# A change to a kernel

A Trainium2 kernel in raw Bass. Each change is traced through the code before it is run; then its result is given, and at the end why.

## The inputs

The reference program's inputs, by name, type and shape:

~~~text
x: float32 [2048, 64]
adj: int32 [2048, 2048]
L0_gnn_W: float32 [64, 64]
L0_gnn_a: float32 [128, 1]
L1_gnn_w_k: float32 [64, 8]
L1_gnn_w_q: float32 [64, 8]
L2_gnn_W: float32 [64, 64]
L2_gnn_a: float32 [128, 1]
L3_gnn_W: float32 [64, 64]
L3_gnn_a: float32 [128, 1]
~~~

## The kernel

This version passes the check below. Parts that the changes do not touch are left out, as marked.

~~~python
from contextlib import ExitStack
import concourse.bass as bass
from concourse import mybir
ALU = mybir.AluOpType
ACT = mybir.ActivationFunctionType
F32 = mybir.dt.float32
BF16 = mybir.dt.bfloat16
F16 = mybir.dt.float16
F8 = mybir.dt.float8e4
U8 = mybir.dt.uint8
AX_X = mybir.AxisListType.X
def graph_layers(nc, x_in, adj_in, weights_in, out, slopes):
    PART = 128
    F = 64
    N = x_in.shape[1] // F * PART
    NT = N // PART
    GT = 4
    NG = NT // GT
    GW = GT * PART
    FV = F + 1
    E = 8
    NL = 3
    LW = 2 * F + 2
    STACK = 9 * E
    STACKM = STACK + 3
    SCORE_SCALE = 1.0 / float(E) ** 0.5
    LN_EPS = 1e-5
    LENGTH_BOUND = float(F) ** 0.5 * 1.001
    BEHIND = 3
    HALF = F * 2
    VP = 2 * FV
    PART_SCALE = 2.0 ** 12
    LN_PART_SCALE = 12 * 0.6931471805599453
    ROUNDING = 2.0 ** -8
    RAISED = 60.0
    HIDE = 2.0 ** 40
    with ExitStack() as ctx:
        def sb(name, shape, dt):
            return ctx.enter_context(nc.sbuf_tensor(name, shape, dt))
        def sem(name):
            return ctx.enter_context(nc.semaphore(name))
        adj = sb("adj", [PART, NG, NT, GW], U8)
        prob = sb("prob", [PART, NG, NT, GW], F32)
        x = sb("x", [PART, NT, F], F32)
        y = sb("y", [PART, NT, F], F32)
        val = sb("val", [PART, 2, NT, FV], F32)
        wts = sb("wts", [F, NL * LW + 2 * E], F32)
        a_rep = [prob[0:F, 0, al, 0:PART + 2] for al in range(NL)]
        w_src = sb("w_src", [F, NL, PART], F32)
        w_ext = sb("w_ext", [F, NL, F + 2], F32)
        w_dst2 = sb("w_dst2", [F, NL], F32)
        ident = sb("ident", [PART, PART], F32)
        identb = sb("identb", [PART, PART], BF16)
        hide = sb("hide", [PART, PART], BF16)
        ones = sb("ones", [F, PART], F32)
        cst = sb("cst", [PART, 3], F32)
        powers = sb("powers", [PART, 3, GT], F32)
        xT = sb("xT", [PART, NG, GW], F32)
        sumsT = sb("sumsT", [PART, 2, GW], F32)
        r_row = sb("r_row", [PART, NG, GW], F32)
        stackT = r_row[:, :, :].rearrange("p g i -> p (g i)").bitcast(BF16).rearrange("p (w g i) -> p w g i", w=2, g=NG)
        kT, qT = stackT[0:STACKM, 0], stackT[0:STACKM, 1]
        prob16 = prob[:, :, :, :].bitcast(F16).rearrange("p g t (a i) -> p g t a i", a=2)
        val16 = val[:, :, :, :].bitcast(F16)
        hidden = adj[:, :, :, :].bitcast(F8)
        row_max = xT[:, :, :].rearrange("p g i -> p (g i)").bitcast(BF16)[:, 0:N].rearrange("p (g i) -> p g i", g=NG)
        max_stage = sumsT[:, :, :].bitcast(BF16).rearrange("p s (a i) -> p s a i", a=2)
        att_stage = [xT[:, 0:2, :], xT[:, 2:4, :], sumsT[:, :, :]]
        d_col = sb("d_col", [PART, NT], F32)
        b_col = sb("b_col", [PART, 2, NT], F32)
        dmax = sb("dmax", [PART, 1], F32)
        dmax1 = sb("dmax1", [1, 1], F32)
        shift = sb("shift", [PART, NL, 4], F32)
        w_norm = sb("w_norm", [PART, NL], F32)
        w_norm2 = sb("w_norm2", [PART, NL], F32)
        rinv = sb("rinv", [PART, NT], F32)
        h = sb("h", [PART, 2, GT, F], F32)
# ... lines 78 to 87 left out
        psum = ctx.enter_context(nc.psum_tensor("psum", [PART, 8, 512], F32))
        TR, SRC, WH, MISC = 4, 5, 6, 7
        def acc(b):
            return psum[:, 2 + b % 2, 0:GT * FV].rearrange("p (t f) -> p t f", f=FV)
        def first_sums(q):
            return psum[:, q // 2, (q % 2) * VP:(q % 2) * VP + HALF + 1]
        def product_sums(k, q):
            return psum[:, k % 2, q * HALF:(q + 1) * HALF]
        def wh(b):
            return psum[:, b, 0:GT * (F + 2)].rearrange("p (t f) -> p t f", f=F + 2)
        def tiles(g):
            return slice(g * GT, (g + 1) * GT)
        def src_bank(k):
            return psum[:, (SRC, WH, TR, MISC)[k] if k < NG else SRC, :]
        def turn_bank(n):
            return psum[0:F, (TR, SRC, WH, MISC)[n] if n < NG else TR, :]
        SLOT = [0, 1, 0]
        x_loaded = sem("x_loaded")
        w_loaded = sem("w_loaded")
        adj_loaded = [sem(f"adj_loaded{n}") for n in range(NG * 4)]
# ... lines 108 to 112 left out
        wa_done = sem("wa_done")
        wcopy_ready = sem("wcopy_ready")
        wsq_ready = sem("wsq_ready")
        wnorm_done = sem("wnorm_done")
# ... lines 117 to 122 left out
        dmax_ready = sem("dmax_ready")
        shift_ready = sem("shift_ready")
        tr_done = sem("tr_done")
        xT_ready = sem("xT_ready")
        wh_done = sem("wh_done")
        src_done = sem("src_done")
        d_ready = sem("d_ready")
        relu_ready = sem("relu_ready")
        r_ready = sem("r_ready")
        b_ready = sem("b_ready")
        weight_ready = sem("weight_ready")
        val_ready = sem("val_ready")
        p_ready = sem("p_ready")
        sums_done = sem("sums_done")
        sumsT_ready = sem("sumsT_ready")
# ... lines 138 to 173 left out
        mT_ready = sem("mT_ready")
        scores_done = sem("scores_done")
        exp_done = sem("exp_done")
        part_act = sem("part_act")
# ... lines 178 to 184 left out
        res_ready = sem("res_ready")
        def norm_at(layer, g):
            return layer * NG + g
        def turn_at(al, g):
            return {0: 0, "h": 1, 1: 2, 2: 3}[al] * NG + g
        LAYER = [0, 2, 3]
        TERM = [1.0, 0.5, 0.0, 1.0 / 6.0]
        block = ctx.enter_context(nc.Block())
        @block.sync
        def _(sp):
            sp.dma_start(x[:, :, :], x_in.rearrange("p (t f) -> p t f", f=F)).then_inc(x_loaded, 16)
            sp.dma_start(wts[:, :], weights_in).then_inc(w_loaded, 16)
            for g in range(NG):
                sp.wait_ge(x_ready, 3 * NG + g + 1)
                sp.dma_start(out[:, g * GT * F:(g + 1) * GT * F],
                             x[:, tiles(g), :].rearrange("p t f -> p (t f)")).then_inc(stored, 16)
            sp.wait_ge(stored, 16 * NG)
        def length_norm_pool(pool, g):
            b = norm_at(0, g) % 2
            pool.wait_ge(length_ready, 4 * (g + 1))
            pool.tensor_tensor(rstd[:, b, 0, :], v[:, b, 0, :], powers[:, 0, :], ALU.pow).then_inc(rstd_ready, 1)
            pool.tensor_tensor(rstd[:, b, 1, :], v[:, b, 1, :], powers[:, 0, :], ALU.pow).then_inc(length_power, 1)
        def split_rows(engine, g):
            rows = y[:, tiles(g), :]
            v16 = val16[:, 1, tiles(g), :]
            scaled = h_scaled[:, :, :]
            engine.wait_ge(hn_ready, g + 1)
            engine.tensor_scalar(scaled, rows, PART_SCALE, None, ALU.mult).then_inc(parts_step, 1)
            engine.wait_ge(parts_step, 3 * g + 1)
            engine.tensor_copy(v16[:, :, 0:F], scaled).then_inc(parts_step, 1)
            engine.wait_ge(parts_step, 3 * g + 2)
            engine.tensor_tensor(v16[:, :, F:HALF], scaled, v16[:, :, 0:F], ALU.subtract).then_inc(parts_step, 1)
        def keys(engine, g, step, n, ready):
            for a in range(3):
                if a > 0:
                    engine.wait_ge(step, n)
                engine.tensor_copy(kq_part[:, a], kq[:, a]).then_inc(step, 1)
                n += 1
                if a < 2:
                    engine.wait_ge(step, n)
                    engine.tensor_tensor(kq[:, a + 1], kq[:, a], kq_part[:, a], ALU.subtract).then_inc(step, 1)
                    n += 1
            engine.wait_ge(step, n)
            ks = k_stack[:, tiles(g), 0:STACK].rearrange("p t (a c e) -> p t a c e", a=3, c=3)
            qs = q_stack[:, tiles(g), 0:STACK].rearrange("p t (a c e) -> p t a c e", a=3, c=3)
# ... lines 230 to 234 left out
        def _(pool):
            pool.memset(ident[:, :], 0.0).then_inc(zeroed, 1)
            for g in range(NG):
                for c in range(4):
                    pool.dma_start(adj[:, g, 4 * c:4 * c + 4, :],
                                   adj_in[g, :, 4 * c * GW:(4 * c + 4) * GW].rearrange("p (t i) -> p t i", i=GW),
                                   max_dma_last_dim=8192).then_inc(adj_loaded[4 * g + c], 16)
                    if g == 0 and c == 0:
                        pool.wait_ge(zeroed, 1)
                        pool.affine_select(out=ident[:, :], in_=ident[:, :], compare_op=ALU.not_equal, fill=1.0,
                                           base=0, pattern=[[-1, PART]], channel_multiplier=1).then_inc(ident_ready, 1)
            pool.wait_ge(wnorm_ready, 1)
            pool.tensor_tensor(w_norm2[:, 1:NL], w_norm[:, 1:NL], powers[:, 1, 0:NL - 1], ALU.pow).then_inc(wnorm_ready, 1)
            pool.wait_ge(wnorm_ready, 2)
            pool.tensor_scalar(shift[:, 1:NL, 0], w_norm2[:, 1:NL], LENGTH_BOUND, 1e-6, ALU.mult, ALU.add).then_inc(bound_ready, 1)
            for g in range(NG):
                length_norm_pool(pool, g)
                split_rows(pool, g)
                if g < NG - 1:
                    pool.wait_ge(kq_read, g + 1)
                    keys(pool, g, kq_step, 5 * g, stacks_ready)
            with pool.Fori(0, 3 * NG // 2) as two:
                for b in range(2):
                    pool.wait_ge(mv_ready, two * 2 + (NG + b + 1))
                    pool.tensor_tensor(v[:, b, 0, :], mv[:, b, :, 1], powers[:, 2, :], ALU.add).then_inc(v_ready, 1)
                    pool.wait_ge(v_ready, two * 2 + (b + 1))
                    pool.tensor_tensor(rstd[:, b, 0, :], v[:, b, 0, :], powers[:, 0, :], ALU.pow).then_inc(rstd_ready, 1)
        def turned_act(act, n, g):
            act.wait_ge(tr_done, n + 1)
            act.activation(xT[0:F, g, :], turn_bank(n), ACT.Copy).then_inc(xT_ready, 1)
        def weights_act(act, al, g):
            k = al * NG + g
            act.wait_ge(shift_ready, 3 * (al + 1))
            act.wait_ge(d_ready, k + 1)
            act.activation(b_col[:, al % 2, tiles(g)], d_col[:, tiles(g)], ACT.Exp, bias=shift[:, al, 2:3],
                           scale=1.0 - slopes[al]).then_inc(b_ready, 1)
            act.activation(val[:, SLOT[al], tiles(g), F], d_col[:, tiles(g)], ACT.Exp, bias=shift[:, al, 3:4],
                           scale=slopes[al]).then_inc(weight_ready, 1)
        def row_act(act, al, g):
            k = al * NG + g
            act.wait_ge(shift_ready, 3 * al + 1)
            act.wait_ge(src_done, k + 1)
            act.activation(r_row[:, g, :], src_bank(k), ACT.Relu, bias=shift[:, al, 1:2],
                           scale=1.0 - slopes[al]).then_inc(relu_ready, 1)
            act.wait_ge(relu_ready, k + 1)
            act.activation(r_row[:, g, :], r_row[:, g, :], ACT.Exp, scale=-1.0,
                           bias=cst[:, 2:3]).then_inc(r_ready, 1)
        def elu_act(act, k, g):
            act.wait_ge(h_ready, k + 1)
            act.activation(e[:, g % 2], h[:, g % 2], ACT.Relu, scale=-1.0).then_inc(neg_ready, 1)
            act.wait_ge(neg_ready, k + 1)
            act.activation(e[:, g % 2], e[:, g % 2], ACT.Exp, scale=-1.0).then_inc(e_ready, 1)
        def next_inputs_act(act, al, g):
            turned_act(act, turn_at(al, g), g)
            weights_act(act, al, g)
            row_act(act, al, g)
        def keys_act(act, g):
            act.wait_ge(kq_done, g + 1)
            if g > 0:
                act.wait_ge(stacks_ready, g)
            act.activation(kq[:, 0], psum[:, WH, 0:GT * 2 * E].rearrange("p (t f) -> p t f", f=2 * E),
                           ACT.Copy).then_inc(kq_read, 1)
        def hide_act(act, g):
            act.wait_ge(p_ready, (g + 1) * NT)
            for c in range(4):
                t = slice(4 * c, 4 * c + 4)
                act.activation(hidden[:, g, t, :], adj[:, g, t, :], ACT.Copy, bias=-1.0, saturate=False).then_inc(hidden_ready, 1)
        def show_act(act, g):
            for c in range(4):
                t = slice(4 * c, 4 * c + 4)
                act.activation(adj[:, g, t, :], hidden[:, g, t, :], ACT.Copy, bias=1.0).then_inc(adj_back, 1)
        def sums_act(act, k, g):
            act.wait_ge(sums_done, k + 1)
            if not isinstance(k, int) or k > 1:
                act.wait_ge(acc_done, k - 1)
            act.activation(sumsT[0:FV, g % 2, :], psum[0:FV, g % 2, :], ACT.Copy).then_inc(sumsT_ready, 1)
        def stack_act(act, g):
            for which, dst in ((0, kT), (1, qT)):
                act.wait_ge(stackT_done, 2 * g + which + 1)
                act.activation(dst[0:STACKM, g, :], turned_stack(which), ACT.Copy).then_inc(stackT_ready, 1)
        def max_act(act, n):
            if not copied_by_act(n):
# ... lines 317 to 321 left out
            else:
                to = max_stage[:, copies(n) % 2]
                before = nth_copied(copies(n) - 2) if copies(n) > 2 else 0
                if MAX_PAIRS[before][0] > 0:
                    act.wait_ge(rowmax_ready, maxima(before))
            act.activation(to, max_pair(n), ACT.Copy).then_inc(max_copied, 1)
        def layer1_act(act):
            for g in range(2):
# ... lines 330 to 340 left out
            for g in range(NG):
                act.wait_ge(mT_done, g + 1)
                act.activation(kT[0:STACKM, g, :], turned_stack(2 + g), ACT.Copy).then_inc(mT_ready, 1)
            for n in range(NG * NT // 2):
                act.wait_ge(scores_done, n + 1)
                if n > 2:
                    act.wait_ge(pa_ready, n - 2)
                act.activation(att_stage[n % 3], pair(n), ACT.Exp, scale=SCORE_SCALE, bias=cst[:, 1:2]).then_inc(exp_done, 1)
                if part_by_act(n):
                    act.wait_ge(exp_done, n + 1)
                    act.activation(attention(n)[:, :, 0, :], att_stage[n % 3], ACT.Copy).then_inc(part_act, 1)
            for g in range(NG):
                show_act(act, g)
            for g in range(NG):
                next_inputs_act(act, 1, g)
        EARLY = 2 * GT
        MAX_PAIRS = ([(jt, 0) for jt in range(EARLY)] + [(jt, 1) for jt in range(EARLY)]
                     + [(jt, half) for jt in range(EARLY, NT) for half in range(2)])
        def max_banks(n):
            return 2 * (n % 2) if n < EARLY else 2 * (n % 4)
        def max_pair(n):
            return psum[:, max_banks(n):max_banks(n) + 2, :]
        def last_in_banks(n):
            return max((m for m in range(n) if max_banks(m) == max_banks(n)), default=None)
        def last_of_half(n):
            return max(m for m in range(n) if MAX_PAIRS[m][1] == MAX_PAIRS[n][1])
        def maxima(n):
            return n if n < EARLY else n - 1
        def wait_max_read(engine, n):
            if copied_by_act(n):
                engine.wait_ge(max_copied, copies(n))
            else:
                engine.wait_ge(rowmax_ready, maxima(n))
        def copied_by_act(n):
            return n % 4 != 3
        def copies(n):
            return n + 1 - (n + 1) // 4
        def nth_copied(i):
            return i - 1 + (i - 1) // 3
        def pair(n):
            return psum[:, 2 + 2 * (n % 3):4 + 2 * (n % 3), :]
        def attention(n):
            g, c = divmod(n, NT // 2)
            return prob16[:, g, 2 * c:2 * c + 2]
        def part_by_act(n):
            return n % 2 == 1
        def turned_stack(which):
            return psum[0:STACKM, (SRC, MISC, 6, 7, 0, 1)[which], :].bitcast(BF16)[:, 0:GW]
        @block.scalar
        def _(act):
            act.wait_ge(consts_ready, 1)
            for g in range(NG):
                turned_act(act, turn_at(0, g), g)
            row_act(act, 0, 0)
            for g in range(NG):
                weights_act(act, 0, g)
            for g in range(1, NG):
                row_act(act, 0, g)
            for g in range(NG):
                if g > 0:
                    turned_act(act, turn_at("h", g - 1), g - 1)
                sums_act(act, g, g)
                if g > 0:
                    keys_act(act, g - 1)
                elu_act(act, g, g)
                if g < NG - 1:
                    hide_act(act, g)
            layer1_act(act)
            for g in range(NG):
                sums_act(act, NG + g, g)
                elu_act(act, NG + g, g)
                next_inputs_act(act, 2, g)
            with act.Fori(0, NG // 2) as two:
                for b in range(2):
                    sums_act(act, two * 2 + (2 * NG + b), b)
                    elu_act(act, two * 2 + (2 * NG + b), b)
        def block_dve(dve, al, g, jt):
            if jt == 0:
                dve.wait_ge(r_ready, al * NG + g + 1)
                if al > 0:
                    dve.wait_ge(adj_back, 4 * (g + 1))
                if al == 1:
                    dve.wait_ge(va_done, 3 * NG + g + 1)
                if al == 2:
                    dve.wait_ge(sums_done, NG + g + 1)
            if jt % GT == 0:
                dve.wait_ge(b_ready, al * NG + jt // GT + 1)
                if al == 0:
                    dve.wait_ge(adj_loaded[4 * g + jt // 4], 16)
            dve.scalar_tensor_tensor(out=prob[:, g, jt, :], in0=r_row[:, g, :], scalar=b_col[:, al % 2, jt:jt + 1],
                                     in1=adj[:, g, jt, :], op0=ALU.max, op1=ALU.mult).then_inc(p_ready, 1)
        def elu_dve(dve, al, g, step):
            k = al * NG + g
            b = k % 2
            a = acc(g)
            if step == 0:
                dve.wait_ge(acc_done, k + 1)
                dve.reciprocal(rinv[:, tiles(g)], a[:, :, F]).then_inc(rinv_ready, 1)
            if step == 1:
                dve.wait_ge(rinv_ready, k + 1)
                dve.tensor_tensor(h[:, b], a[:, :, 0:F], rinv[:, tiles(g)].unsqueeze(2).to_broadcast([PART, GT, F]),
# ... lines 442 to 446 left out
            if step == 3:
                dve.wait_ge(e_ready, k + 1)
                dve.wait_ge(y0_ready, k + 1)
                dve.scalar_tensor_tensor(out=y[:, tiles(g), :], in0=e[:, b], scalar=-1.0, in1=y[:, tiles(g), :],
                                         op0=ALU.add, op1=ALU.add).then_inc(y_ready, 1)
        def layer_norm_dve(dve, layer, g, step):
            i = norm_at(layer, g)
            b = i % 2
# ... lines 455 to 482 left out
        def unit_rows_dve(dve, g):
            dve.wait_ge(x_ready, g + 1)
            dve.wait_ge(length_power, g + 1)
            dve.tensor_tensor(y[:, tiles(g), :], x[:, tiles(g), :],
                              rstd[:, norm_at(0, g) % 2, 1, :].unsqueeze(2).to_broadcast([PART, GT, F]),
                              ALU.mult).then_inc(hn_ready, 1)
        def shift_dve(dve, al):
            c = shift[:, al, 0:1]
            for n, (factor, raised) in enumerate(((1.0 - slopes[al], 0.0), (slopes[al] - 1.0, RAISED), (-slopes[al], 0.0))):
                dve.tensor_scalar(shift[:, al, 1 + n:2 + n], c, factor, raised, ALU.mult, ALU.add).then_inc(shift_ready, 1)
        def d_dve(dve, al, g):
            dve.wait_ge(wh_done, al * NG + g + 1)
            dve.tensor_copy(d_col[:, tiles(g)], wh(g if al == 0 else WH)[:, :, F + 1]).then_inc(d_ready, 1)
        def values_dve(dve, al, g):
            dve.wait_ge(weight_ready, al * NG + g + 1)
            v_g = val[:, SLOT[al], tiles(g), :]
            dve.tensor_tensor(v_g[:, :, 0:F], wh(g if al == 0 else WH)[:, :, 0:F],
                              v_g[:, :, F:F + 1].to_broadcast([PART, GT, F]), ALU.mult).then_inc(val_ready, 1)
        BESIDE = {6: "elu0", 7: "elu1", 8: "elu2", 9: "elu3", 10: "norm0", 11: "norm1", 13: "norm2",
                  14: "unit", 19: "d", 20: "values"}
        BESIDE_EARLY = {4: "elu0", 5: "elu1", 6: "elu2", 7: "elu3", 8: "norm0", 9: "norm1", 10: "norm2",
                        11: "d, values"}
        BESIDE_LAST = {1: "elu0", 2: "elu1", 3: "hide0, elu2", 4: "elu3", 5: "norm0", 7: "norm1, hide1",
# ... lines 506 to 530 left out
        def hide_dve(dve, c):
            t = slice(4 * c, 4 * c + 4)
            dve.tensor_scalar(hidden[:, NG - 1, t, :], adj[:, NG - 1, t, :], -1.0, None, ALU.add,
                              saturate=False).then_inc(hidden_last, 1)
        def blocks_dve(dve, first, groups):
            for n in range(first, (len(groups) + 2) * NT):
                if n < len(groups) * NT:
                    block_dve(dve, *groups[n // NT], n % NT)
                for k, (al, g) in enumerate(groups):
                    if n >= (k + 1) * NT:
                        group_step_dve(dve, al, g, n - (k + 1) * NT)
        def product_dve(dve, n, g):
            product_sums_dve(dve, n, g)
            product_rows_dve(dve, n, g)
# ... lines 545 to 557 left out
        def product_rows_dve(dve, n, g):
# ... lines 559 to 573 left out
            if n > 0:
                dve.wait_ge(res_ready, (NG if n == 3 else 0) + g + 1)
            dve.scalar_tensor_tensor(out=y[:, tiles(g), :], in0=rows, scalar=TERM[n] / PART_SCALE,
                                     in1=before[:, tiles(g), :], op0=ALU.mult,
                                     op1=ALU.add).then_inc(y_ready if n == 3 else res_ready, 1)
        def max_dve(dve, n):
            jt, half = MAX_PAIRS[n]
# ... lines 581 to 595 left out
        def layer1_dve(dve):
            for n in range(EARLY, 2 * NT):
                max_dve(dve, n)
            for g in range(NG):
                dve.wait_ge(rowmax_turned, g + 1)
                dve.tensor_reduce(mx[:, 0, tiles(g)], psum[:, g, 0:GW // 2].bitcast(BF16).rearrange("p (t j) -> p t j", j=PART),
                                  AX_X, ALU.max, negate=True).then_inc(mx_ready, 1)
            dve.wait_ge(mx_ready, NG)
            dve.tensor_scalar(mx[:, 1, :], mx[:, 0, :], 1.0 - ROUNDING, None, ALU.mult).then_inc(mx_low, 1)
# ... lines 605 to 648 left out
        def _(dve):
            dve.memset(ones[:, :], 1.0)
            dve.memset(cst[:, 0:1], 0.0)
            dve.memset(cst[:, 1:2], LN_PART_SCALE)
            dve.memset(cst[:, 2:3], RAISED)
            dve.memset(powers[:, 0, :], -0.5)
            dve.memset(powers[:, 1, :], 0.5)
            dve.memset(powers[:, 2, :], LN_EPS)
            dve.memset(val16[:, 1, :, HALF:HALF + 1], 1.0)
            dve.memset(k_stack[:, :, STACK:STACKM], 0.0).then_inc(consts_ready, 1)
            dve.wait_ge(w_loaded, 16)
            for al in range(NL):
                o = al * LW + 2 * F
                dve.tensor_copy(w_ext[:, al, 0:F], wts[:, al * LW:al * LW + F])
                dve.tensor_copy(a_rep[al][:, 0:PART], wts[:, o:o + 1].to_broadcast([F, PART]))
                last = dve.tensor_copy(a_rep[al][:, PART:PART + 2], wts[:, o:o + 2])
            last.then_inc(arep_ready, 1)
            dve.wait_ge(wa_done, 1)
            for al in range(NL):
                dve.tensor_copy(w_ext[:, al, F:F + 2], psum[0:F, al, PART:PART + 2]).then_inc(wcopy_ready, 1)
            for al in range(NL):
                dve.tensor_copy(w_src[:, al, :], psum[0:F, al, 0:PART]).then_inc(wcopy_ready, 1)
            dve.wait_ge(wcopy_ready, 2 * NL)
            dve.tensor_tensor(w_dst2[:, :], w_ext[:, :, F + 1], w_ext[:, :, F + 1], ALU.mult).then_inc(wsq_ready, 1)
            dve.wait_ge(ident_ready, 1)
            dve.tensor_scalar(hide[:, :], ident[:, :], HIDE, None, ALU.mult)
            dve.tensor_copy(identb[:, :], ident[:, :]).then_inc(consts_ready, 1)
            for g in range(NG):
                d_dve(dve, 0, g)
            dve.wait_ge(d_ready, NG)
            dve.tensor_reduce(dmax[:, :], d_col[:, :], AX_X, ALU.max).then_inc(dmax_part, 1)
            dve.wait_ge(wnorm_done, 1)
            dve.tensor_copy(w_norm[:, 1:NL], psum[:, MISC, 256:256 + NL - 1]).then_inc(wnorm_ready, 1)
            dve.wait_ge(dmax_turned, 1)
            dve.tensor_reduce(dmax1[:, :], psum[0:1, MISC, 0:PART], AX_X, ALU.max).then_inc(dmax_one, 1)
            dve.wait_ge(dmax_spread, 1)
            dve.tensor_copy(shift[:, 0, 0:1], psum[:, MISC, 384:385]).then_inc(dmax_ready, 1)
            dve.wait_ge(dmax_ready, 1)
            shift_dve(dve, 0)
            for g in range(NG):
                values_dve(dve, 0, g)
            dve.wait_ge(bound_ready, 1)
            for al in range(1, NL):
                shift_dve(dve, al)
            blocks_dve(dve, 0, [(0, g) for g in range(NG)])
            layer1_dve(dve)
            blocks_dve(dve, NT, [(al, g) for al in (1, 2) for g in range(NG)])
        def turn_pe(pe, n, src, g, given, count):
            pe.wait_ge(given, count)
            if n >= NG:
                pe.wait_ge(xT_ready, n)
            if n == NG:
                pe.wait_ge(relu_ready, NG)
            for q in range(GT):
                last = pe.transpose(turn_bank(n)[:, q * PART:(q + 1) * PART], src[:, g * GT + q, 0:F], ident[:, :])
            last.then_inc(tr_done, 1)
        def wh_pe(pe, al, g):
            k = al * NG + g
            pe.wait_ge(xT_ready, turn_at(al, g) + 1)
            if al > 0 and g > 0:
                pe.wait_ge(val_ready, k)
            for q in range(GT):
                last = pe.matmul(wh(g if al == 0 else WH)[:, q, :], xT[0:F, g, q * PART:(q + 1) * PART], w_ext[:, al, :],
                                 start=(q == 0), stop=(q == GT - 1), skip_group_check=True)
            last.then_inc(wh_done, 1)
        def src_pe(pe, al, g):
            k = al * NG + g
            if al == 0:
                pe.wait_ge(xT_ready, NG)
            else:
                pe.wait_ge(relu_ready, k)
            pe.matmul(src_bank(k), w_src[:, al, :], xT[0:F, g, :], start=True, stop=True).then_inc(src_done, 1)
        def keys_pe(pe, g):
            pe.wait_ge(xT_ready, turn_at("h", g) + 1)
            if g > 0:
                pe.wait_ge(kq_read, g)
            for q in range(GT):
                last = pe.matmul(psum[:, WH, q * 2 * E:(q + 1) * 2 * E], xT[0:F, g, q * PART:(q + 1) * PART],
                                 wts[:, NL * LW:NL * LW + 2 * E], start=(q == 0), stop=(q == GT - 1),
                                 skip_group_check=True)
            last.then_inc(kq_done, 1)
        def turn_rows_pe(pe, al, g):
            turn_pe(pe, turn_at(al, g), x, g, x_ready, NG * LAYER[al - 1] + g + 1 if al == 2 else NG + g + 1)
        def inputs_pe(pe, al, g):
            wh_pe(pe, al, g)
            src_pe(pe, al, g)
        def turn_back_pe(pe, k):
            pe.wait_ge(sumsT_ready, k + 1)
            if k > 1:
                pe.wait_ge(h_ready, k - 1)
            for q in range(GT):
                last = pe.transpose(acc(k)[:, q, :], sumsT[0:FV, k % 2, q * PART:(q + 1) * PART], ident[0:FV, 0:FV])
            last.then_inc(acc_done, 1)
        def group_sums_pe(pe, al, g):
            k = al * NG + g
            for jt in range(NT):
                pe.wait_ge(p_ready, k * NT + jt + 1)
                if jt % GT == 0:
                    pe.wait_ge(val_ready, al * NG + jt // GT + 1)
                if jt == 0 and al == 0:
                    pe.wait_ge(val_ready, NG)
                if jt == 0 and al == 1 and g < 2:
                    pe.wait_ge(va_read, 4 * NG - 1 + g)
                if jt == 0 and k > 1:
                    pe.wait_ge(sumsT_ready, k - 1)
                last = pe.matmul(psum[0:FV, k % 2, :], val[:, SLOT[al], jt, :], prob[:, g, jt, :],
                                 start=(jt == 0), stop=(jt == NT - 1))
                if jt == NT - 1:
                    last.then_inc(sums_done, 1)
                if jt == 1 and (g > 0 or al == 2):
                    turn_back_pe(pe, k - 1)
                if al == 0 and g > 0 and jt == 15:
                    turn_pe(pe, turn_at("h", g - 1), y, g - 1, hn_ready, g)
                if al == 0 and g > 1 and jt == 1:
                    keys_pe(pe, g - 2)
                if al == 1 and g == 0 and jt == 7:
                    turn_rows_pe(pe, 1, NG - 1)
                if al == 1 and g == 0 and jt == 9:
                    inputs_pe(pe, 1, NG - 1)
                if al == 1 and g > 0 and jt == 13:
                    turn_rows_pe(pe, 2, g - 1)
                if al == 1 and g > 0 and jt == 15:
                    inputs_pe(pe, 2, g - 1)
                if al == 2 and g == 0 and jt == 9:
                    turn_rows_pe(pe, 2, NG - 1)
                if al == 2 and g == 0 and jt == 11:
                    inputs_pe(pe, 2, NG - 1)
            if g == NG - 1 and al != 1:
                turn_back_pe(pe, k)
            if g == NG - 1 and al == 0:
                keys_pe(pe, NG - 2)
        def turn_stack_pe(pe, which, g, stack):
            for q in range(GT):
                last = pe.transpose(turned_stack(which)[:, q * PART:(q + 1) * PART], stack[:, g * GT + q, :], identb[:, :])
            return last
        def stack_pe(pe, g):
            if g == NG - 1:
                pe.wait_ge(stacks_last, 1)
            else:
                pe.wait_ge(stacks_ready, g + 1)
            for which, stack in ((0, k_stack), (1, q_stack)):
                if g > 0:
                    pe.wait_ge(stackT_ready, 2 * g - 1 + which)
                turn_stack_pe(pe, which, g, stack).then_inc(stackT_done, 1)
        def max_pe(pe, n):
            jt, half = MAX_PAIRS[n]
            if half == 1 and jt % GT == 0:
                pe.wait_ge(hidden_last, jt // GT + 1)
            if last_in_banks(n) is not None:
                wait_max_read(pe, last_in_banks(n))
            for a in range(2):
                last = scores_pe(pe, max_pair(n)[:, a, :], jt, 2 * half + a, STACK)
            last.then_inc(max_scores, 1)
        def layer1_pe(pe):
            pe.wait_ge(relu_ready, NG)
            for g in range(2):
                stack_pe(pe, g)
# ... lines 806 to 833 left out
            for n in range(NG * pairs + BEHIND):
                if n < NG * pairs:
# ... lines 836 to 841 left out
                    for a in range(2):
                        last = scores_pe(pe, pair(n)[:, a, :], 2 * (n % pairs) + a, n // pairs, STACKM)
                    last.then_inc(scores_done, 1)
                if n >= BEHIND:
                    g, c = divmod(n - BEHIND, pairs)
# ... lines 847 to 852 left out
                    for jt in (2 * c, 2 * c + 1):
                        for q in range(GT):
                            for a in range(2):
                                last = pe.matmul(first_sums(q), prob16[:, g, jt, a, q * PART:(q + 1) * PART],
                                                 val16[:, 1, jt, 0:HALF + 1], start=(jt == 0 and q % 2 == 0 and a == 0),
                                                 stop=(jt == NT - 1 and a == 1), skip_group_check=True)
                    if c == pairs - 1:
                        last.then_inc(va_done, 1)
            for n in range(1, 4):
                for g in range(NG):
                    k = n * NG + g
                    pe.wait_ge(va_read, max(k - 1, NG))
                    for jt in range(NT):
                        if g == 0 and jt % GT == 0:
                            pe.wait_ge(va_ready, (n - 1) * NG + jt // GT + 1)
                        for q in range(GT):
                            for a in range(2):
                                last = pe.matmul(product_sums(k, q), prob16[:, g, jt, a, q * PART:(q + 1) * PART],
                                                 val16[:, (n + 1) % 2, jt, 0:HALF], start=(q == 0 and jt == 0 and a == 0),
                                                 stop=(jt == NT - 1 and a == 1), skip_group_check=True)
                        if n == 3 and g > 0 and jt == 11:
                            turn_rows_pe(pe, 1, g - 1)
                        if n == 3 and g > 0 and jt == 14:
                            inputs_pe(pe, 1, g - 1)
                    last.then_inc(va_done, 1)
        def scores_pe(pe, to, jt, g, rows):
            pe.matmul(to, hide[:, :], hidden[:, g, jt, :], start=True, stop=False)
            return pe.matmul(to, qT[0:rows, jt // GT, (jt % GT) * PART:(jt % GT + 1) * PART], kT[0:rows, g, :],
                             start=False, stop=True)
        @block.tensor
        def _(pe):
            pe.wait_ge(consts_ready, 1)
            for n in range(8):
                pe.matmul(psum[:, 3, 0:PART], ones[:, :], ones[:, :], start=True, stop=True)
            pe.wait_ge(ident_ready, 1)
            pe.wait_ge(x_loaded, 16)
            for g in range(NG):
                turn_pe(pe, turn_at(0, g), x, g, x_loaded, 16)
            pe.wait_ge(arep_ready, 1)
            pe.wait_ge(w_loaded, 16)
            for al in range(NL):
                last = pe.matmul(psum[0:F, al, 0:PART + 2], wts[:, al * LW + F:al * LW + 2 * F], a_rep[al],
                                 start=True, stop=True)
            last.then_inc(wa_done, 1)
            pe.wait_ge(wcopy_ready, 2 * NL)
            for g in range(NG):
                wh_pe(pe, 0, g)
            pe.wait_ge(wsq_ready, 1)
            pe.wait_ge(consts_ready, 1)
            pe.wait_ge(xT_ready, NG)
            pe.matmul(psum[:, MISC, 256:256 + NL - 1], ones[:, :], w_dst2[:, 1:NL], start=True, stop=True).then_inc(wnorm_done, 1)
            pe.wait_ge(dmax_part, 1)
            pe.wait_ge(wnorm_ready, 1)
            pe.transpose(psum[0:1, MISC, 0:PART], dmax[:, :], ident[:, :]).then_inc(dmax_turned, 1)
            src_pe(pe, 0, 0)
            pe.wait_ge(dmax_one, 1)
            pe.matmul(psum[:, MISC, 384:385], ones[0:1, :], dmax1[:, :], start=True, stop=True).then_inc(dmax_spread, 1)
            src_pe(pe, 0, 1)
            src_pe(pe, 0, 2)
            pe.wait_ge(dmax_ready, 1)
            src_pe(pe, 0, 3)
            for al in range(NL):
                for g in range(NG):
                    group_sums_pe(pe, al, g)
                if al == 0:
                    layer1_pe(pe)
def kernel(x, adj, L0_gnn_W, L0_gnn_a, L1_gnn_w_k, L1_gnn_w_q, L2_gnn_W, L2_gnn_a, L3_gnn_W, L3_gnn_a):
# ... lines 920 to 923 left out
    n, f = x.shape
    part, group = 128, 512
    x_rows = np.ascontiguousarray(np.asarray(x).reshape(n // part, part, f).transpose(1, 0, 2)).reshape(part, -1)
    adj_t = np.ascontiguousarray(np.asarray(adj).T.reshape(n // part, part, n // group, group).transpose(2, 1, 0, 3))
    adj_t = adj_t.reshape(n // group, part, -1)
    columns = []
    for w, a in ((L0_gnn_W, L0_gnn_a), (L2_gnn_W, L2_gnn_a), (L3_gnn_W, L3_gnn_a)):
# ... lines 931 to 935 left out
    args = [nc.dram_tensor(name, a.shape, _mybir.dt.from_np(a.dtype), kind="ExternalInput").ap()
            for name, a in arrays.items()]
    out = nc.dram_tensor("out_rows", x_rows.shape, _mybir.dt.float32, kind="ExternalOutput").ap()
# ... lines 939 to 942 left out
~~~

## The check

Each version is built for the chip and then run in the instruction-level simulator with its race detector on. The run must end, and the outputs must be finite and agree with the reference within bounds. A version can fail by a data race, a semaphore race, a deadlock, NaN or inf, wrong values, a read of memory that it has not written, or a refusal by the build. The simulator fills memory that was never written with NaN and refuses most reads of bytes that still belong to an earlier tile. The race detector takes semaphore waits and drains, with what follows from them, as order. Queue order serves between TensorE's matmuls and transposes, except in the row-tile case below; on another engine it does not order a compute instruction's write after an earlier compute instruction's read, whatever the distance. It also counts as data races, when nothing orders them, two engines on one PSUM bank and 32-partition quadrant, reads included; two matmuls from different row tiles of one tiling mode into one bank and quadrant; and two Pool instructions in which different Q7 cores both read or both write the same 16 partitions, the cores being counted from each operand's start partition. A wait on an engine's compute instruction covers its earlier compute instructions. Most reads of SBUF or PSUM bytes last written under another tensor's name are refused, padding included.

## Change 1, to the kernel above

~~~diff
--- before.py
+++ after.py
@@ -46,7 +46,9 @@
         val = sb("val", [PART, 2, NT, FV], F32)
         wts = sb("wts", [F, NL * LW + 2 * E], F32)
         a_rep = [prob[0:F, 0, al, 0:PART + 2] for al in range(NL)]
-        w_src = sb("w_src", [F, NL, PART], F32)
+        w_src = sb("w_src", [F, PART], F32)
+        whT = sb("whT", [F + 2, GW], F32)
+        r_one = sb("r_one", [F + 1, GW], F32)
         w_ext = sb("w_ext", [F, NL, F + 2], F32)
         w_dst2 = sb("w_dst2", [F, NL], F32)
         ident = sb("ident", [PART, PART], F32)
@@ -66,6 +68,7 @@
         row_max = xT[:, :, :].rearrange("p g i -> p (g i)").bitcast(BF16)[:, 0:N].rearrange("p (g i) -> p g i", g=NG)
         max_stage = sumsT[:, :, :].bitcast(BF16).rearrange("p s (a i) -> p s a i", a=2)
         att_stage = [xT[:, 0:2, :], xT[:, 2:4, :], sumsT[:, :, :]]
+        r_rows = nc.dram_tensor("r_rows", [(NL - 1) * NG, GW], F32, kind="Internal").ap()
         d_col = sb("d_col", [PART, NT], F32)
         b_col = sb("b_col", [PART, 2, NT], F32)
         dmax = sb("dmax", [PART, 1], F32)
@@ -97,8 +100,8 @@
             return psum[:, b, 0:GT * (F + 2)].rearrange("p (t f) -> p t f", f=F + 2)
         def tiles(g):
             return slice(g * GT, (g + 1) * GT)
-        def src_bank(k):
-            return psum[:, (SRC, WH, TR, MISC)[k] if k < NG else SRC, :]
+        def src_bank(g):
+            return psum[:, (SRC, WH, TR, MISC)[g], :]
         def turn_bank(n):
             return psum[0:F, (TR, SRC, WH, MISC)[n] if n < NG else TR, :]
         SLOT = [0, 1, 0]
@@ -127,7 +130,12 @@
         wh_done = sem("wh_done")
         src_done = sem("src_done")
         d_ready = sem("d_ready")
+        whT_done = sem("whT_done")
+        whT_copied = sem("whT_copied")
         relu_ready = sem("relu_ready")
+        one_ready = sem("one_ready")
+        r_written = sem("r_written")
+        r_spread = [sem(f"r_spread{n}") for n in range(2 * NG)]
         r_ready = sem("r_ready")
         b_ready = sem("b_ready")
         weight_ready = sem("weight_ready")
@@ -194,6 +202,17 @@
         def _(sp):
             sp.dma_start(x[:, :, :], x_in.rearrange("p (t f) -> p t f", f=F)).then_inc(x_loaded, 16)
             sp.dma_start(wts[:, :], weights_in).then_inc(w_loaded, 16)
+            for al in range(1, NL):
+                for g in range(NG):
+                    n = (al - 1) * NG + g
+                    sp.wait_ge(one_ready, n + 1)
+                    if al == 1:
+                        sp.wait_ge(scores_done, NG * NT // 2)
+                    else:
+                        sp.wait_ge(p_ready, (NG + g + 1) * NT)
+                    sp.dma_start(r_rows[n:n + 1, :], r_one[F:F + 1, :]).then_inc(r_written, 16)
+                    sp.wait_ge(r_written, 16 * (n + 1))
+                    sp.dma_start(r_row[:, g, :], r_rows[n:n + 1, :].to_broadcast([PART, GW])).then_inc(r_spread[n], 16)
             for g in range(NG):
                 sp.wait_ge(x_ready, 3 * NG + g + 1)
                 sp.dma_start(out[:, g * GT * F:(g + 1) * GT * F],
@@ -270,24 +289,33 @@
                            scale=1.0 - slopes[al]).then_inc(b_ready, 1)
             act.activation(val[:, SLOT[al], tiles(g), F], d_col[:, tiles(g)], ACT.Exp, bias=shift[:, al, 3:4],
                            scale=slopes[al]).then_inc(weight_ready, 1)
-        def row_act(act, al, g):
-            k = al * NG + g
-            act.wait_ge(shift_ready, 3 * al + 1)
-            act.wait_ge(src_done, k + 1)
-            act.activation(r_row[:, g, :], src_bank(k), ACT.Relu, bias=shift[:, al, 1:2],
-                           scale=1.0 - slopes[al]).then_inc(relu_ready, 1)
-            act.wait_ge(relu_ready, k + 1)
-            act.activation(r_row[:, g, :], r_row[:, g, :], ACT.Exp, scale=-1.0,
-                           bias=cst[:, 2:3]).then_inc(r_ready, 1)
+        def row_act(act, g):
+            act.wait_ge(shift_ready, 1)
+            act.wait_ge(src_done, g + 1)
+            act.activation(r_row[:, g, :], src_bank(g), ACT.Relu, bias=shift[:, 0, 1:2],
+                           scale=1.0 - slopes[0]).then_inc(relu_ready, 1)
+            act.wait_ge(relu_ready, g + 1)
+            act.activation(r_row[:, g, :], r_row[:, g, :], ACT.Exp, scale=-1.0, bias=cst[:, 2:3]).then_inc(r_ready, 1)
         def elu_act(act, k, g):
             act.wait_ge(h_ready, k + 1)
             act.activation(e[:, g % 2], h[:, g % 2], ACT.Relu, scale=-1.0).then_inc(neg_ready, 1)
             act.wait_ge(neg_ready, k + 1)
             act.activation(e[:, g % 2], e[:, g % 2], ACT.Exp, scale=-1.0).then_inc(e_ready, 1)
         def next_inputs_act(act, al, g):
+            k = al * NG + g
             turned_act(act, turn_at(al, g), g)
+            act.wait_ge(whT_done, k - NG + 1)
+            if k > NG:
+                act.wait_ge(wh_done, k)
+            act.activation(whT[:, :], psum[0:F + 2, SRC, :], ACT.Copy).then_inc(whT_copied, 1)
+            if k > NG:
+                act.wait_ge(r_written, 16 * (k - NG))
+            act.activation(r_one[F:F + 1, :], psum[F:F + 1, SRC, :], ACT.Relu, bias=shift[F:F + 1, al, 1:2],
+                           scale=1.0 - slopes[al]).then_inc(relu_ready, 1)
+            act.wait_ge(relu_ready, k + 1)
+            act.activation(r_one[F:F + 1, :], r_one[F:F + 1, :], ACT.Exp, scale=-1.0,
+                           bias=cst[F:F + 1, 2:3]).then_inc(one_ready, 1)
             weights_act(act, al, g)
-            row_act(act, al, g)
         def keys_act(act, g):
             act.wait_ge(kq_done, g + 1)
             if g > 0:
@@ -391,11 +419,11 @@
             act.wait_ge(consts_ready, 1)
             for g in range(NG):
                 turned_act(act, turn_at(0, g), g)
-            row_act(act, 0, 0)
+            row_act(act, 0)
             for g in range(NG):
                 weights_act(act, 0, g)
             for g in range(1, NG):
-                row_act(act, 0, g)
+                row_act(act, g)
             for g in range(NG):
                 if g > 0:
                     turned_act(act, turn_at("h", g - 1), g - 1)
@@ -416,7 +444,10 @@
                     elu_act(act, two * 2 + (2 * NG + b), b)
         def block_dve(dve, al, g, jt):
             if jt == 0:
-                dve.wait_ge(r_ready, al * NG + g + 1)
+                if al == 0:
+                    dve.wait_ge(r_ready, g + 1)
+                else:
+                    dve.wait_ge(r_spread[(al - 1) * NG + g], 16)
                 if al > 0:
                     dve.wait_ge(adj_back, 4 * (g + 1))
                 if al == 1:
@@ -666,9 +697,8 @@
             dve.wait_ge(wa_done, 1)
             for al in range(NL):
                 dve.tensor_copy(w_ext[:, al, F:F + 2], psum[0:F, al, PART:PART + 2]).then_inc(wcopy_ready, 1)
-            for al in range(NL):
-                dve.tensor_copy(w_src[:, al, :], psum[0:F, al, 0:PART]).then_inc(wcopy_ready, 1)
-            dve.wait_ge(wcopy_ready, 2 * NL)
+            dve.tensor_copy(w_src[:, :], psum[0:F, 0, 0:PART]).then_inc(wcopy_ready, 1)
+            dve.wait_ge(wcopy_ready, NL + 1)
             dve.tensor_tensor(w_dst2[:, :], w_ext[:, :, F + 1], w_ext[:, :, F + 1], ALU.mult).then_inc(wsq_ready, 1)
             dve.wait_ge(ident_ready, 1)
             dve.tensor_scalar(hide[:, :], ident[:, :], HIDE, None, ALU.mult)
@@ -702,22 +732,29 @@
             for q in range(GT):
                 last = pe.transpose(turn_bank(n)[:, q * PART:(q + 1) * PART], src[:, g * GT + q, 0:F], ident[:, :])
             last.then_inc(tr_done, 1)
-        def wh_pe(pe, al, g):
+        def wh_pe(pe, g):
+            pe.wait_ge(xT_ready, g + 1)
+            for q in range(GT):
+                last = pe.matmul(wh(g)[:, q, :], xT[0:F, g, q * PART:(q + 1) * PART], w_ext[:, 0, :],
+                                 start=(q == 0), stop=(q == GT - 1), skip_group_check=True)
+            last.then_inc(wh_done, 1)
+        def src_pe(pe, g):
+            pe.wait_ge(xT_ready, NG)
+            pe.matmul(src_bank(g), w_src[:, :], xT[0:F, g, :], start=True, stop=True).then_inc(src_done, 1)
+        def whT_pe(pe, al, g):
             k = al * NG + g
             pe.wait_ge(xT_ready, turn_at(al, g) + 1)
-            if al > 0 and g > 0:
+            pe.wait_ge(relu_ready, k)
+            pe.wait_ge(whT_copied, k - NG)
+            pe.matmul(psum[0:F + 2, SRC, :], w_ext[:, al, :], xT[0:F, g, :], start=True, stop=True).then_inc(whT_done, 1)
+        def wh_back_pe(pe, al, g):
+            k = al * NG + g
+            pe.wait_ge(whT_copied, k - NG + 1)
+            if k > NG:
                 pe.wait_ge(val_ready, k)
             for q in range(GT):
-                last = pe.matmul(wh(g if al == 0 else WH)[:, q, :], xT[0:F, g, q * PART:(q + 1) * PART], w_ext[:, al, :],
-                                 start=(q == 0), stop=(q == GT - 1), skip_group_check=True)
+                last = pe.transpose(wh(WH)[:, q, :], whT[:, q * PART:(q + 1) * PART], ident[0:F + 2, 0:F + 2])
             last.then_inc(wh_done, 1)
-        def src_pe(pe, al, g):
-            k = al * NG + g
-            if al == 0:
-                pe.wait_ge(xT_ready, NG)
-            else:
-                pe.wait_ge(relu_ready, k)
-            pe.matmul(src_bank(k), w_src[:, al, :], xT[0:F, g, :], start=True, stop=True).then_inc(src_done, 1)
         def keys_pe(pe, g):
             pe.wait_ge(xT_ready, turn_at("h", g) + 1)
             if g > 0:
@@ -729,9 +766,6 @@
             last.then_inc(kq_done, 1)
         def turn_rows_pe(pe, al, g):
             turn_pe(pe, turn_at(al, g), x, g, x_ready, NG * LAYER[al - 1] + g + 1 if al == 2 else NG + g + 1)
-        def inputs_pe(pe, al, g):
-            wh_pe(pe, al, g)
-            src_pe(pe, al, g)
         def turn_back_pe(pe, k):
             pe.wait_ge(sumsT_ready, k + 1)
             if k > 1:
@@ -739,6 +773,11 @@
             for q in range(GT):
                 last = pe.transpose(acc(k)[:, q, :], sumsT[0:FV, k % 2, q * PART:(q + 1) * PART], ident[0:FV, 0:FV])
             last.then_inc(acc_done, 1)
+        NEXT_INPUTS = [((1, 0, jt), 1, NG - 1, step) for step, jt in enumerate((6, 8, 10))]
+        NEXT_INPUTS += [((2, 0, jt), 2, NG - 1, step) for step, jt in enumerate((8, 9, 11))]
+        for g in range(NG - 1):
+            NEXT_INPUTS += [((1, g + 1, 13), 2, g, 0), ((1, g + 1, 15), 2, g, 1),
+                            ((1, g + 2, 2) if g < NG - 2 else (2, 0, 2), 2, g, 2)]
         def group_sums_pe(pe, al, g):
             k = al * NG + g
             for jt in range(NT):
@@ -761,18 +800,9 @@
                     turn_pe(pe, turn_at("h", g - 1), y, g - 1, hn_ready, g)
                 if al == 0 and g > 1 and jt == 1:
                     keys_pe(pe, g - 2)
-                if al == 1 and g == 0 and jt == 7:
-                    turn_rows_pe(pe, 1, NG - 1)
-                if al == 1 and g == 0 and jt == 9:
-                    inputs_pe(pe, 1, NG - 1)
-                if al == 1 and g > 0 and jt == 13:
-                    turn_rows_pe(pe, 2, g - 1)
-                if al == 1 and g > 0 and jt == 15:
-                    inputs_pe(pe, 2, g - 1)
-                if al == 2 and g == 0 and jt == 9:
-                    turn_rows_pe(pe, 2, NG - 1)
-                if al == 2 and g == 0 and jt == 11:
-                    inputs_pe(pe, 2, NG - 1)
+                for where, layer, group, step in NEXT_INPUTS:
+                    if where == (al, g, jt):
+                        (turn_rows_pe, whT_pe, wh_back_pe)[step](pe, layer, group)
             if g == NG - 1 and al != 1:
                 turn_back_pe(pe, k)
             if g == NG - 1 and al == 0:
@@ -870,10 +900,8 @@
                                 last = pe.matmul(product_sums(k, q), prob16[:, g, jt, a, q * PART:(q + 1) * PART],
                                                  val16[:, (n + 1) % 2, jt, 0:HALF], start=(q == 0 and jt == 0 and a == 0),
                                                  stop=(jt == NT - 1 and a == 1), skip_group_check=True)
-                        if n == 3 and g > 0 and jt == 11:
-                            turn_rows_pe(pe, 1, g - 1)
-                        if n == 3 and g > 0 and jt == 14:
-                            inputs_pe(pe, 1, g - 1)
+                        if n == 3 and g > 0 and jt in (9, 12, 15):
+                            (turn_rows_pe, whT_pe, wh_back_pe)[(9, 12, 15).index(jt)](pe, 1, g - 1)
                     last.then_inc(va_done, 1)
         def scores_pe(pe, to, jt, g, rows):
             pe.matmul(to, hide[:, :], hidden[:, g, jt, :], start=True, stop=False)
@@ -894,9 +922,9 @@
                 last = pe.matmul(psum[0:F, al, 0:PART + 2], wts[:, al * LW + F:al * LW + 2 * F], a_rep[al],
                                  start=True, stop=True)
             last.then_inc(wa_done, 1)
-            pe.wait_ge(wcopy_ready, 2 * NL)
-            for g in range(NG):
-                wh_pe(pe, 0, g)
+            pe.wait_ge(wcopy_ready, NL + 1)
+            for g in range(NG):
+                wh_pe(pe, g)
             pe.wait_ge(wsq_ready, 1)
             pe.wait_ge(consts_ready, 1)
             pe.wait_ge(xT_ready, NG)
@@ -904,13 +932,13 @@
             pe.wait_ge(dmax_part, 1)
             pe.wait_ge(wnorm_ready, 1)
             pe.transpose(psum[0:1, MISC, 0:PART], dmax[:, :], ident[:, :]).then_inc(dmax_turned, 1)
-            src_pe(pe, 0, 0)
+            src_pe(pe, 0)
             pe.wait_ge(dmax_one, 1)
             pe.matmul(psum[:, MISC, 384:385], ones[0:1, :], dmax1[:, :], start=True, stop=True).then_inc(dmax_spread, 1)
-            src_pe(pe, 0, 1)
-            src_pe(pe, 0, 2)
+            src_pe(pe, 1)
+            src_pe(pe, 2)
             pe.wait_ge(dmax_ready, 1)
-            src_pe(pe, 0, 3)
+            src_pe(pe, 3)
             for al in range(NL):
                 for g in range(NG):
                     group_sums_pe(pe, al, g)
~~~

### Trace

1. The diff, hunk by hunk.
 - `w_src` shrinks to `[F, PART]`; `whT` [66,512] and `r_one` [65,512] are added; DRAM `r_rows` [8,512] is added.
 - `src_bank(g)` serves layer 0 only. New semaphores: `whT_done`, `whT_copied`, `one_ready`, `r_written`, `r_spread[0..7]`.
 - SP gains a loop of eight store and broadcast-load pairs into `r_row`.
 - ACT: `row_act` is layer 0 only; `next_inputs_act` copies `whT` and makes one row of r on partition 64.
 - DVE: `block_dve` waits on `r_spread` for layers 1 and 2; one `w_src` copy remains, with `wcopy_ready` at `NL + 1`.
 - PE: `wh_pe` and `src_pe` become layer 0 only; `whT_pe` (bank SRC) and `wh_back_pe` (bank WH) are new. `NEXT_INPUTS` and `jt in (9, 12, 15)` place the three steps.

2. Sizes: NT = 16, GT = 4, NG = 4, F = 64. Net growth is 512 - 1536 + 2048 + 2048 = 3072 bytes per partition. Lines 78 to 87 hold further allocations, so no total can be formed.

3. Are the new operands legal and right? `psum[0:F + 2, SRC, :]` is 512 fp32, one whole bank, as the Trainium skill allows for one matmul. Stationary `w_ext[:, al, :]` is [64,66], moving `xT[0:F, g, :]` is [64,512]. Column F of `w_ext` comes from `a_rep` column PART, which is `wts[:, o]`, the same vector that was broadcast into `w_src`; so partition 64 holds the source score. The ACT row uses partition 64 for input, output, bias and `cst`. The back transposes take [66,128] to [128,66] in WH at offset 66q, ending at column 264. All of this fits.

4. Who writes before the first read? `whT[:, :]` is written whole before `whT_copied`; `r_one[F:F+1]` is written by Relu, then Exp, before `one_ready`; `r_rows[n]` is written by the first DMA and read after `sp.wait_ge(r_written, 16 * (n + 1))`. Only one `r_written` DMA is ever in flight, so 16(n+1) can be met in one way only. Closed.

5. Can the broadcast overwrite `r_row` bytes still in use? In layer 1 the bytes hold `stackT`, read by the score matmuls; `sp.wait_ge(scores_done, NG * NT // 2)` is 32, all of them. ACT's writes there precede `one_ready`. In layer 2, g = 0 waits for `p_ready` 80, which is the end of blocks (1,0); g = 3 waits for 128. Closed.

6. Reuse of `whT`, `r_one` and SRC. For k = 5 ACT waits `wh_done` 5, which covers the transposes of k = 4, and `r_written` 16, the store for n = 0. PE waits `relu_ready` 5 and `whT_copied` 1 before rewriting SRC, and ACT's Relu of k = 4 is its last read of that bank. For k = 4 `xT_ready` 9 covers every earlier ACT read of pairs in banks 4 to 7. Closed.

7. Layer 1 inputs. Groups 0 to 2 run in the last product at `jt` 9, 12, 15. Group 3 runs at (1,0,6), (1,0,8), (1,0,10). The matmul at (1,0,12) needs `val_ready` 8, which follows `wh_back_pe(1, 3)` at 10. The DVE block (1,0,12) needs `b_ready` 8, also after step 10, while PE at 10 needs only `p_ready` 75. No cycle shows here. The surrounding DVE placement in `layer1_dve` is left out and is not guessed at.

8. Layer 2 inputs, g = 0. The list gives `(1, 1, 13)` turn, `(1, 1, 15)` whT, and `(1, g + 2, 2)` = (1,2,2) for `wh_back_pe(2, 0)`. Before the change `inputs_pe(pe, 2, g - 1)`, which contained `wh_pe`, ran at (1,1,15). So `wh_done` 9 (4 for layer 0, 4 for layer 1, then this one) moves from before group (1,2) to its third tile.
 What does PE need between those points? Group (1,2) has k = 6. At jt = 0 it waits `sumsT_ready` 5, the sums of k = 4. At jt = 1: `if jt == 1 and (g > 0 or al == 2): turn_back_pe(pe, k - 1)`, so `turn_back_pe(5)`, whose first line is `pe.wait_ge(sumsT_ready, k + 1)`, `sumsT_ready` 6.

9. Who raises `sumsT_ready` to 6? Only `sums_act` raises it in the printed code: four times in layer 0, k = 4 for the fifth, k = 5 for the sixth. The ACT program is `for g in range(NG): sums_act(act, NG + g, g); elu_act(...); next_inputs_act(act, 2, g)`. So `sums_act(5)` comes after all of `next_inputs_act(act, 2, 0)`.

10. What does that call wait for? Its last line is `weights_act(act, al, g)`, with `act.wait_ge(d_ready, k + 1)`, here k = 8, so `d_ready` 9. `d_ready` is raised by `d_dve(2, 0)`, which begins `dve.wait_ge(wh_done, al * NG + g + 1)`, `wh_done` 9. That is the increment of `wh_back_pe(2, 0)` at (1,2,2).
 The chain: PE at (1,2,1) waits for ACT's `sums_act(5)`; ACT stands in `weights_act(2, 0)` waiting for DVE's `d_ready` 9; DVE's copy waits for `wh_done` 9; PE issues that only after (1,2,1). PE executes its waits in program order, so it cannot reach jt = 2.

11. Can a hidden line break the cycle? `group_step_dve` is left out, but `d_dve` itself is printed and cannot raise `d_ready` without its `wh_done` wait. `wh_done` has two printed increments, in `wh_pe` (layer 0) and `wh_back_pe`. ACT's main program is printed in full around the loop, and the diff changes nothing in its order. The count `sumsT_ready` 6 agrees with its use at `turn_back_pe(0)`, which waits for 1. The cycle does not depend on timing.

12. The same pattern repeats for g = 1: `wh_back_pe(2, 1)` at (1,3,2) stands behind `turn_back_pe(6)`, which needs `sums_act(6)`, behind `next_inputs_act(2, 1)`. For g = 2, (2,0,2) stands behind `turn_back_pe(7)`. Only g = 3, at (2,0,8), (2,0,9), (2,0,11), has `turn_back_pe(7)` already behind it and is not caught.

13. Remaining places: `wcopy_ready` totals 3 + 1 = 4 = `NL + 1` on both waiters. `r_ready` now reaches 4, and layer 0 waits for at most 4. The SP loop waits only on events that precede its own consumers, and the output stores follow it.

14. Weighing: the data movement, counts and reuse of the new buffers close. The placement of the third input step after the jt = 1 turn-back makes a cycle among PE, ACT and DVE that every schedule meets in layer 1, group 2. No printed line gives an earlier race or a refused operand. The forecast is that the run stops there with engines waiting on each other.

Verdict before the run: it deadlocks (chance of passing: 3 in 100).

### Result

The version deadlocked.

~~~text
DeadlockException: Deadlock detected!
simulate(): machine quiescent with 19 timeline(s) still parked — deadlock:
  core 0 I-1595: parked on SemWait { wait: SyncWait { sync_type: semaphore, id: 137, ant_name: Some("wh_done"), wait_mode: sem_ge_imm, wait_value: Some(9), wait_reg: None }, receive_overhead_ns: 7 }
  core 0 I-238: parked on SemWait { wait: SyncWait { sync_type: semaphore, id: 168, ant_name: Some("mv_ready"), wait_mode: sem_ge_reg, wait_value: None, wait_reg: Some("Pool_tmp_235") }, receive_overhead_ns: 35 }
  core 0 I-4891: parked on SemWait { wait: SyncWait { sync_type: semaphore, id: 159, ant_name: Some("sumsT_ready"), wait_mode: sem_ge_imm, wait_value: Some(6), wait_reg: None }, receive_overhead_ns: 12 }
[cut]
~~~

## Trying a fix

Steps 8 to 12 found this fault. `wh_done` 9 is what `d_dve(2, 0)` awaits (I-1595), `sumsT_ready` 6 what `turn_back_pe(5)` awaits (I-4891); the message is then cut. A repair must put all three `wh_back_pe(2, g)` calls before the next turn-back.

~~~diff
--- before.py
+++ after.py
@@ -777,6 +777,5 @@
         NEXT_INPUTS += [((2, 0, jt), 2, NG - 1, step) for step, jt in enumerate((8, 9, 11))]
         for g in range(NG - 1):
-            NEXT_INPUTS += [((1, g + 1, 13), 2, g, 0), ((1, g + 1, 15), 2, g, 1),
-                            ((1, g + 2, 2) if g < NG - 2 else (2, 0, 2), 2, g, 2)]
+            NEXT_INPUTS += [((1, g + 1, 13), 2, g, 0), ((1, g + 1, 14), 2, g, 1), ((1, g + 1, 15), 2, g, 2)]
         def group_sums_pe(pe, al, g):
             k = al * NG + g
~~~

At `jt` 15 the transposes need only `whT_copied`, which ACT raises before `weights_act`, and `val_ready` of the group before, so `wh_done` 9, 10 and 11 come before the turn-backs of k = 5, 6 and 7. Counts and sizes stay. The left-out DVE placement is the main risk: the last group of layer 1 now gets its values at (1,0,10) instead of 9, and a later race may have been hidden. Passing is likely. Chance of passing: 77 in 100.

The patched version passed the check.

The run confirms that the cycle is gone and that no later race or wrong value was hidden for this check; the patched version was not run on a chip. The patch cures the fault and keeps the change whole. It leaves one tile's sum matmul, not three, between `whT_pe` and the transposes. "A repair must put all three" is too strong if it means moving these calls: moving the turn-back from `jt == 1` to behind tile 2's `wh_back_pe` also breaks the cycle (not run).

## Why change 1 failed

The rule comes from the code: each engine's program meets its waits in order, so an increment issued behind a wait cannot serve what that wait depends on. Before the change, `inputs_pe(pe, 2, g - 1)` at `jt == 15` put this work before the next group, and so before its turn-back. The same semaphore cycle would hang a chip (not run).

The trace in hindsight. Steps 8 to 10 decided it, and they hold. Step 12's repeats, (1,3,2) behind `turn_back_pe(6)` and (2,0,2) behind `turn_back_pe(7)`, were never reached in the failing run, and the patch moves both. Step 2 could form no space total and step 7 left the placement in `layer1_dve` open. The patched version passed with only the last two steps' placement for groups 0 to 2 of layer 2 changed, which settles both for this check, along with the new DRAM broadcast of steps 4 and 5. Step 11 set `group_step_dve` aside, and the deadlock bears that out.

To carry over. When work that raises a semaphore is moved later in one engine's program, list every wait the move puts ahead of it, and follow each through the other engines' program order to see whether it needs that same increment.
